# A change to a kernel

A Trainium2 kernel in Tile for eight cores. Each change is traced through the code before it is run; then its result is given, and at the end why.

## The inputs

From the reference program:

~~~python
kernel_name = 'mk_seq_preln_d2_jaxref_r8_9781be'
~~~

The reference program's inputs, by name, type and shape, before any split over the cores:

~~~text
L0_attn_x: bfloat16 [8, 256, 128]
L0_attn_Wqa: bfloat16 [128, 64]
L0_attn_Wqb: bfloat16 [64, 128]
L0_attn_Wkva: bfloat16 [128, 32]
L0_attn_Wkvb: bfloat16 [32, 64]
L0_attn_Wout: bfloat16 [128, 128]
L0_attn_bout: bfloat16 [128]
L0_ffn_W1: bfloat16 [8, 128, 512]
L0_ffn_b1: bfloat16 [8, 512]
L0_ffn_W2: bfloat16 [8, 512, 128]
L0_ffn_b2: bfloat16 [8, 128]
L0_ffn_gate_W: bfloat16 [128, 8]
L0_ffn_shared_W: bfloat16 [128, 128]
L0_ffn_shared_b: bfloat16 [128]
L0_ffn_gamma: bfloat16 [128]
L0_ffn_beta: bfloat16 [128]
L1_attn_norm_w: bfloat16 [128]
L1_attn_Wq: bfloat16 [128, 128]
L1_attn_Wk: bfloat16 [128, 128]
L1_attn_Wv: bfloat16 [128, 128]
L1_attn_Wo: bfloat16 [128, 128]
L1_attn_Wu: bfloat16 [128, 128]
L1_ffn_gate_w: bfloat16 [128, 8]
L1_ffn_gate_b: bfloat16 [8]
L1_ffn_w1: bfloat16 [8, 128, 512]
L1_ffn_b1: bfloat16 [8, 512]
L1_ffn_w2: bfloat16 [8, 512, 128]
L1_ffn_b2: bfloat16 [8, 128]
~~~

## The kernel

This version passes the check below. Parts that the changes do not touch are left out, as marked.

~~~python
import numpy as np
import ml_dtypes
from contextlib import ExitStack
import concourse.bass as bass
import concourse.tile as tile
from concourse import mybir
F32 = mybir.dt.float32
BF = mybir.dt.bfloat16
ALU = mybir.AluOpType
AF = mybir.ActivationFunctionType
AX = mybir.AxisListType
P = 128
def input_shard_spec():
    return {"L0_attn_x": (("core_a", "core_b", "hbm"), None, None)}
def _const_bf():
    i = np.arange(P)
    maskq = np.where(i[None, :] > i[:, None], -30000.0, 0.0)
    same = (i[:, None] // 32) == (i[None, :] // 32)
# ... lines 19 to 23 left out
    perm = np.zeros((P, 2, 2, P))
# ... lines 25 to 50 left out
def kernel(tc, ins, outs):
    nc = tc.nc
    V, S, G, T, SY = nc.vector, nc.scalar, nc.gpsimd, nc.tensor, nc.sync
# ... lines 54 to 57 left out
    cb_d = nc.inline_tensor(cb_np, name="cbf")
# ... lines 59 to 62 left out
    with tc.tile_pool(name="sb", bufs=1) as sb, tc.tile_pool(name="wk", bufs=2) as wk, es:
        made = {}
        def st(shape, dt, name):
            if name not in made:
                made[name] = sb.tile(shape, dt, name=name)
            return made[name]
# ... lines 69 to 73 left out
        def phase(**tags):
            close_phase()
            ph_["n"] += 1
            ph_["stack"] = ExitStack()
            ph_["ps"] = ph_["stack"].enter_context(
                tc.tile_pool(name=f"ps{ph_['n']}", bufs=1, space=bass.MemoryType.PSUM, reuse_waits="tile"))
            ph_["tags"] = tags
        def bank(name, tag="b", dt=F32):
            return ph_["ps"].tile([P, 512 if dt == F32 else 1024], dt, name=name, tag=tag, bufs=ph_["tags"][tag])
        es.enter_context(tc.manual_schedule(engines={ET.Activation, ET.PE, ET.DVE}))
        es.callback(close_phase)
        phase(b=8)
# ... lines 86 to 99 left out
        f0_gate = st([P, 8], BF, "f0_gate")
# ... lines 101 to 106 left out
        rows = st([1, 128 + 8], BF, "rows")
        SY.dma_start(out=rows[:, 0:128], in_=ins["L0_ffn_shared_b"][:].unsqueeze(0))
        SY.dma_start(out=rows[:, 128:136], in_=ins["L1_ffn_gate_b"][:].unsqueeze(0))
        W1, W2, B2 = [], [], []
# ... lines 111 to 115 left out
        lw = st([P, 5, P], BF, "lw")
        nw = st([P, 1], BF, "nw")
# ... lines 118 to 130 left out
        SY.dma_start(out=nw[:], in_=ins["L1_attn_norm_w"][:].unsqueeze(1))
        f1_gate = st([P, 8], BF, "f1_gate")
        SY.dma_start(out=f1_gate[:], in_=ins["L1_ffn_gate_w"][:, :])
# ... lines 134 to 140 left out
        G.memset(onesb[:], 1.0)
        ones = onesb[0:1, :]
        identt = st([P, P], BF, "identt")
        G.affine_select(out=identt[:], in_=onesb[:], pattern=[[-1, P]], compare_op=ALU.is_equal, fill=0.0,
                        base=0, channel_multiplier=1)
        ident = identt[:]
        keep = st([P, P], BF, "keep")
# ... lines 148 to 153 left out
        S.preload_act_table_set("natural_log_exp_and_others")
        def stats_a(x, i, name):
            mv = st([P, 2, 2], F32, name + "mv")
            b6 = wk.tile([P, 6], F32, name=f"{name}b6{i}", tag="b6", bufs=4)
            V.bn_stats(out=b6[:], in_=x[:, i, :])
            V.bn_aggr(out=mv[:, i, :], in_=b6[:])
            return mv
        def rsqrt(mv, i, name, scale=1.0, bias=None):
            rs = st([P, 2], F32, name + "rs")
            ln_ = wk.tile([P, 1], F32, name=f"{name}ln{i}", tag="ln_", bufs=4)
            S.activation(out=ln_[:], in_=mv[:, i, 1:2], func=AF.Ln, scale=scale, bias=eps5 if bias is None else bias)
            S.activation(out=rs[:, i:i + 1], in_=ln_[:], func=AF.Exp, scale=-0.5)
            return rs
        def warm(n, tag="b"):
            ph_["w"] = ph_.get("w", 0) + 1
            d = bank(f"warm{ph_['w']}", tag)
            for _ in range(n):
                T.matmul(d[:], lhsT=ident, rhs=W1[0][:, 0, :], start=True, stop=True, skip_group_check=True)
        def transposes(name, srcs, tag="b"):
            pt = bank(name, tag, BF)
            for k, s_ in enumerate(srcs):
                T.transpose(out=pt[:, k * P:(k + 1) * P], in_=s_, identity=ident)
            return pt
        qb = st([P, 2, 16, 32], BF, "qb")
        kb = st([P, 2, 4, 32], BF, "kb")
        wc = st([96, 352], BF, "wc")
        vau = st([P, 2, 4, 9], BF, "vau")
        V.memset(wc[:], 0.0)
        V.memset(qb[:], 0.0)
        G.memset(kb[:], 0.0)
        G.memset(kb[:, :, :, 24:25], 1.0)
# ... lines 185 to 190 stand in the diff
        S.copy(out=xT[:], in_=pxt[:, 0:256])
        pw = bank("pw")
        T.matmul(pw[:, 0:96], lhsT=ident, rhs=wa[:], start=True, stop=False)
        T.matmul(pw[:, 0:96], lhsT=negj[:], rhs=wa[:], start=False, stop=True)
        wah = st([P, 96], BF, "wah")
        wal = st([P, 96], BF, "wal")
# ... lines 197 to 201 left out
        G.tensor_copy(out=qd, in_=q4)
        G.tensor_copy(out=wc[64:96, 128:160].rearrange("p (g d) -> p g d", g=4), in_=k4[:, :, :, 0])
        G.tensor_copy(out=wc[64:96, 320:352].rearrange("p (g d) -> p g d", g=4), in_=k4[:, :, :, 1])
        V.tensor_copy(out=wah[:], in_=pw[:, 0:96])
        V.tensor_copy(out=qsd[:, :, :, 0::2], in_=q4[:, :, :, 1::2])
        V.tensor_tensor(out=wal[:], in0=pw[:, 0:96], in1=wah[:], op=ALU.subtract)
        V.tensor_copy(out=qsd[:, :, :, 1::2], in_=q4[:, :, :, 0::2])
        V.tensor_copy(out=ksd[:, :, 0::2], in_=k4[:, :, 1::2, 0])
        V.tensor_copy(out=ksd[:, :, 1::2], in_=k4[:, :, 0::2, 0])
        pqa = bank("pqa")
# ... lines 212 to 217 left out
        V.tensor_copy(out=qah[:], in_=pqa[0:96, 0:256])
        V.tensor_tensor(out=qal[:], in0=pqa[0:96, 0:256], in1=qah[:], op=ALU.subtract)
# ... lines 220 to 223 left out
        for i in range(2):
            V.tensor_scalar(out=cst[:, i, :], in0=cf[:, 16 * i:16 * i + 16], scalar1=rs0[:, i:i + 1], scalar2=None, op0=ALU.mult)
        for i in range(2):
            pq = bank(f"pq{i}")
            pqs.append(pq)
            T.matmul(pq[:, 0:352], lhsT=qah[:, i * P:(i + 1) * P], rhs=wc[:], start=True, stop=False)
            T.matmul(pq[:, 0:352], lhsT=qal[:, i * P:(i + 1) * P], rhs=wc[:], start=False, stop=True)
        def rope_mul(i):
            V.tensor_tensor(
                out=rot[:, i].rearrange("p c (h d) -> p c h d", d=8),
                in0=pqs[i][:, 0:320].rearrange("p (c h d) -> p c h d", c=2, d=8),
                in1=cst[:, i, :].rearrange("p (c d) -> p c d", c=2).unsqueeze(2).to_broadcast([P, 2, 20, 8]),
                op=ALU.mult)
        def rope_add(i):
            V.tensor_tensor(out=rr[:, i], in0=rot[:, i, 0, :], in1=rot[:, i, 1, :], op=ALU.add)
            rq = rr[:, i, 0:128].rearrange("p (h d) -> p h d", d=8)
            rk = rr[:, i, 128:160].rearrange("p (h d) -> p h d", d=8)
            S.copy(out=kb[:, i, :, 0:16].rearrange("p h (c d) -> p h c d", c=2),
                   in_=rk.unsqueeze(2).to_broadcast([P, 4, 2, 8]))
            S.copy(out=qb[:, i, :, 0:24].rearrange("p h (c d) -> p h c d", c=3)[:, :, 0::2, :],
                   in_=rq.unsqueeze(2).to_broadcast([P, 16, 2, 8]))
            S.activation(out=vau[:, i, :, 0:8], in_=pqs[i][:, 320:352].rearrange("p (g d) -> p g d", g=4),
                         func=AF.Copy, scale=rs0[:, i:i + 1])
            return rq, rk
        def low_terms(i, rq, rk):
            V.tensor_tensor(out=kb[:, i, :, 16:24], in0=rk, in1=kb[:, i, :, 0:8], op=ALU.subtract)
            V.tensor_tensor(out=qb[:, i, :, 8:16], in0=rq, in1=qb[:, i, :, 0:8], op=ALU.subtract)
# ... lines 251 to 258 left out
        def q_transpose(name, with_k):
            pts = [bank(f"{name}{jj}", "b", BF) for jj in range(2)]
            pkt = bank(name + "k", "b", BF) if with_k else None
            for i in range(2):
                if with_k:
                    T.transpose(out=pkt[:, i * P:(i + 1) * P], in_=kb[:, i].rearrange("p g c -> p (g c)"), identity=ident)
                for j in range(4):
                    T.transpose(out=pts[j // 2][:, (j % 2) * 256 + i * P:(j % 2) * 256 + (i + 1) * P],
                                in_=qb[:, i, 4 * j:4 * j + 4, :].rearrange("p g c -> p (g c)"), identity=ident)
            if with_k:
                V.tensor_copy(out=kT[:], in_=pkt[:, 0:256])
            for jj in range(2):
                (S.copy if jj else V.tensor_copy)(
                    out=qT[:, 2 * jj:2 * jj + 2], in_=pts[jj][:, 0:512].rearrange("p (j t) -> p j t", j=2))
        q_transpose("qTp", True)
        xp = st([P, 2, P], F32, "xp")
        for i in range(2):
            G.tensor_tensor(out=xp[:, i, :], in0=x0[:, i, :], in1=boutb[:], op=ALU.add)
        x1 = st([P, 2, P], F32, "x1")
        flag = st([1, 1], mybir.dt.int32, "flag")
        def attn0(check):
            phase(po=2, s=6)
            pos = [bank(f"po{i}", "po") for i in range(2)]
            o_ps = [po[:, 0:144].rearrange("p (h d) -> p h d", d=9) for po in pos]
            units = [(p, g) for p in range(3) for g in range(4)]
            pTs, masks = {}, {}
            def scores(u):
                p, g = u
                s2 = bank(f"s{p}{g}", "s")
                r = slice(32 * g, 32 * g + 32)
# ... lines 289 to 293 left out
                pT = pTs[u] = wk.tile([P, 512], BF, name=f"pT{p}{g}", tag="pT", bufs=12)
                S.activation(out=pT[:], in_=s2[:], func=AF.Exp, scale=float(8 ** -0.5))
                if p < 2:
                    v_ = pT[:].rearrange("p (j i t) -> p j i t", j=2, i=2)[:, :, 0, :]
                else:
                    v_ = pT[:].rearrange("p (j t) -> p j t", j=4)
# ... lines 300 to 306 stand in the diff
                first = u == (0, 0)
                for jj in range(2 if p < 2 else 4):
                    h = 4 * g + jj + (2 * p if p < 2 else 0)
                    if p < 2:
                        b = 2 * jj * P
                        T.matmul(o_ps[0][:, h, :], lhsT=pT[:, b:b + P], rhs=vau[:, 0, g, :],
                                 start=first and jj == 0, stop=True, skip_group_check=True)
                        T.matmul(o_ps[1][:, h, :], lhsT=pT[:, b + P:b + 256], rhs=vau[:, 0, g, :],
                                 start=first and jj == 0, stop=False, skip_group_check=True)
                    else:
# ... lines 317 to 334 stand in the diff
                px[i] = bank(f"px{i}", "s")
                T.matmul(px[i][:, 0:P], lhsT=oT[:, i, :], rhs=wout[:], start=True, stop=True)
            def residual(i):
                V.tensor_tensor(out=x1[:, i, :], in0=px[i][:, 0:P], in1=xp[:, i, :], op=ALU.add)
            U = units
            for k in range(6):
                scores(U[k])
            for k in range(0, 12, 2):
                mask(U[k])
                if k == 8:
                    finish(0)
                mask(U[k + 1])
# ... lines 347 to 349 left out
                    scores(U[k + 6])
                    scores(U[k + 7])
                if k == 8:
                    project(0)
            residual(0)
# ... lines 355 to 362 stand in the diff
            ok = st([P, 2, 32], F32, "ok")
            rs_ = rsum[:].rearrange("p i h -> p (i h)")
            V.tensor_scalar(out=ok[:, 0], in0=rs_, scalar1=1e-30, scalar2=None, op0=ALU.is_gt)
# ... lines 366 to 374 stand in the diff
            maskb = c_("maskq").unsqueeze(1).to_broadcast([P, 4, P])
            for kind, (qi, ki) in enumerate([(0, 0), (1, 1), (1, 0)]):
                for g in range(4):
                    sc = bank(f"sc{kind}{g}")
                    r = slice(32 * g, 32 * g + 24)
                    o = sc[:].rearrange("p (j k) -> p j k", j=4)
                    if kind < 2:
                        T.matmul(o, lhsT=ident, rhs=maskb, start=True, stop=False, skip_group_check=True)
                    for j in range(4):
                        T.matmul(o[:, j, :], lhsT=qT[r, j, qi * P:(qi + 1) * P], rhs=kT[r, ki * P:(ki + 1) * P],
                                 start=(kind == 2), stop=True, skip_group_check=True)
                    V.tensor_reduce(out=mx[:, kind, g, :], in_=o, axis=AX.X, op=ALU.max)
            qb4 = qb[:].rearrange("p i (j g) c -> p i g j c", g=4)
            V.tensor_scalar(out=qb4[:, 0, :, :, 24], in0=mx[:, 0], scalar1=-1.0, scalar2=None, op0=ALU.mult)
            V.tensor_tensor(out=mx[:, 1], in0=mx[:, 1], in1=mx[:, 2], op=ALU.max)
# ... lines 390 to 396 stand in the diff
            hT = st([P, 256], BF, f"hT{l}")
            hlT = st([P, 256], BF, f"hlT{l}")
            rs = st([P, 2], F32, f"f{l}rs")
            def evict(dst, pt, i):
                if l == 0:
                    V.tensor_copy(out=dst[:, i * P:(i + 1) * P], in_=pt[:, 0:P])
                else:
                    V.tensor_copy(out=dst[:].rearrange("p (q m) -> p q m", q=2)[:, :, 64 * i:64 * i + 64],
                                  in_=pt[:, 0:P].rearrange("p (m q) -> p q m", q=2))
            def norm(i):
                m_, r_ = mv[:, i, 0:1], rs[:, i:i + 1]
                V.tensor_scalar(out=hh[:, i, :], in0=x[:, i, :], scalar1=m_, scalar2=r_, op0=ALU.subtract, op1=ALU.mult)
                G.tensor_scalar(out=hf[:, i, :], in0=x[:, i, :], scalar1=m_, scalar2=r_, op0=ALU.subtract, op1=ALU.mult)
                G.tensor_tensor(out=hl[:, i, :], in0=hf[:, i, :], in1=hh[:, i, :], op=ALU.subtract)
# ... lines 411 to 417 stand in the diff
                S.preload_act_table_set("gelu_and_others")
            evict(hT, transposes(f"ph{l}0", [hh[:, 0, :]], "y"), 0)
            norm(1)
# ... lines 421 to 460 stand in the diff
                py = bank(f"py{l}{e}{i}", "y")
                for c in range(4):
                    T.matmul(py[:, 0:P], lhsT=hs[c // 2][:, c % 2, i * P:(i + 1) * P], rhs=W2[l][:, e, c, :],
# ... lines 464 to 486 stand in the diff
                    pb1 = bank("pb1", "h", BF)
                    for l in range(2):
# ... lines 489 to 534 stand in the diff
            for i in range(2):
                rs = rsqrt(mv, i, "o")
            def scaled(i):
                V.scalar_tensor_tensor(out=x2[:, i], in0=acc[:, i], scalar=mv[:, i, 0:1], in1=gb[:, 0, :],
                                       op0=ALU.subtract, op1=ALU.mult)
            def added(i):
                V.scalar_tensor_tensor(out=x2[:, i], in0=x2[:, i], scalar=rs[:, i:i + 1], in1=x1b[:, i],
                                       op0=ALU.mult, op1=ALU.add)
            return x2, scaled, added
# ... lines 544 to 556 stand in the diff
            mv = stats_a(x2, 0, "c")
            added(1)
            stats_a(x2, 1, "c")
            for i in range(2):
                rx = rsqrt(mv, i, "cx", 1.0 + 1e-6, eps11)
            for i in range(2):
                rz = rsqrt(mv, i, "c")
            pts = []
# ... lines 565 to 576 stand in the diff
            va2 = st([P, 2, 16, 9], BF, "va2")
# ... lines 578 to 584 stand in the diff
                exs.append(ex)
# ... lines 586 to 614 stand in the diff
                    if n < 4:
                        m = 32 * (n + 1)
                        T.matmul(o, lhsT=pqk[0:m, 0, 128:256], rhs=vflat[0][0:m], start=True, stop=True)
                    else:
# ... lines 619 to 666 stand in the diff
                                   scalar=float(128 ** -0.5), in1=cf[:, 32:50].rearrange("p (i n) -> p i n", i=2)[:, :, 0:8],
                                   op0=ALU.mult, op1=ALU.add)
            lm = st([P, 2], F32, "lm")
# ... lines 670 to 684 stand in the diff
                G.tensor_tensor(out=xg[:, i], in0=z[:, i], in1=x2[:, i], op=ALU.add)
            gT = st([8, 256], BF, "gT")
            ao = st([P, 2, P], BF, "ao")
            aoT = st([P, 2, P], BF, "aoT")
# ... lines 689 to 722 stand in the diff
                             rhs=gT[:, i * P:(i + 1) * P], start=True, stop=True)
                S.copy(out=pgs[:, a:b, :].rearrange("p n t -> p (n t)"), in_=pG[:, 0:(b - a) * P])
                return i, a, b
# ... lines 726 to 776 stand in the diff
        rv = nc.values_load(flag[0:1, 0:1], min_val=0, max_val=P)
        with tc.If(rv < P):
            row_max()
            ffn1(*attn1(*ffn0(*attn0(False), False)))
            close_phase()
        every = st([P, 8, 256], BF, "every")
        with tc.collective(replica_groups=[list(range(8))], shared_outs=[every[:]], sems=1) as cc:
            (recv,) = cc.sems
            inc = cc.remote_dma_broadcast_einops(every[:], mine[:].rearrange("p i d -> p (i d)"), remote_sem=recv,
                                                 repeat="R p f -> S p R f")
            cc.wait_inc(recv, inc, acquire=[every[:]])
        SY.dma_start(out=out.rearrange("b (p q) d -> p b (q d)", q=2), in_=every[:])
~~~

## The check

Each version is built for the chip and then run in the instruction-level simulator with its race detector on. The run must end, and the outputs must be finite and agree with the reference within bounds. A version can fail by a data race, a semaphore race, a deadlock, NaN or inf, wrong values, a read of memory that it has not written, or a refusal by the build. The simulator fills memory that was never written with NaN and refuses most reads of bytes that still belong to an earlier tile. Tile gives a tile its slot at its first write; tiles of one tag take their slots in the order in which the code first writes them, while other ready work may be reordered; a deadlock over slots is found when the kernel is built. The race detector takes semaphore waits and drains, with what follows from them, as order. Queue order serves between TensorE's matmuls and transposes, except in the row-tile case below; on another engine it does not order a compute instruction's write after an earlier compute instruction's read, whatever the distance. It also counts as data races, when nothing orders them, two engines on one PSUM bank and 32-partition quadrant, reads included; two matmuls from different row tiles of one tiling mode into one bank and quadrant; and two Pool instructions in which different Q7 cores both read or both write the same 16 partitions, the cores being counted from each operand's start partition. A wait on an engine's compute instruction covers its earlier compute instructions. Most reads of SBUF or PSUM bytes last written under another tensor's name are refused, padding included.

## Change 1, to the kernel above

~~~diff
--- before.py
+++ after.py
@@ -185,6 +185,9 @@
         G.memset(vau[:], 1.0)
         G.affine_select(out=keep[:], in_=onesb[:], pattern=[[1, P]], compare_op=ALU.is_ge, fill=0.0,
                         base=0, channel_multiplier=-1)
+        keep64 = st([P, 64], BF, "keep64")
+        for h in range(2):
+            G.tensor_copy(out=keep64[64 * h:64 * h + 64, :], in_=keep[64 * h:64 * h + 64, 64 * h:64 * h + 64])
         pxt = transposes("pxt", [x0[:, 0, :], x0[:, 1, :]])
         xT = st([P, 256], BF, "xT")
         mv0 = [stats_a(x0, i, "a") for i in range(2)][0]
@@ -300,7 +303,11 @@
                 masks[u] = (v_, 2 if p < 2 else 4)
             def mask(u):
                 v_, n = masks[u]
-                V.tensor_tensor(out=v_, in0=v_, in1=keep[:].unsqueeze(1).to_broadcast([P, n, P]), op=ALU.mult)
+                kp = keep[:].unsqueeze(1).to_broadcast([P, n, P])
+                if check:
+                    V.tensor_tensor(out=v_, in0=v_, in1=kp, op=ALU.mult)
+                else:
+                    V.scalar_tensor_tensor(out=v_, in0=v_, scalar=1e30, in1=kp, op0=ALU.min, op1=ALU.mult)
             def values(u):
                 p, g = u
                 pT = pTs[u]
@@ -317,18 +324,14 @@
                         T.matmul(o_ps[1][:, h, :], lhsT=pT[:, jj * P:(jj + 1) * P], rhs=vau[:, 1, g, :],
                                  start=False, stop=True, skip_group_check=True)
             rsum = st([P, 2, 16], F32, "rsum")
-            rec = st([P, 2, 16], F32, "rec")
             ob = st([P, 2, P], BF, "ob")
             oT = st([P, 2, P], BF, "oT")
             px = [None, None]
             mv = [None]
             def finish(i):
-                V.reciprocal(out=rec[:, i, :], in_=o_ps[i][:, :, 8])
+                V.reciprocal(out=rsum[:, i, :], in_=o_ps[i][:, :, 8])
                 V.tensor_tensor(out=ob[:, i, :].rearrange("p (h d) -> p h d", d=8), in0=o_ps[i][:, :, 0:8],
-                                in1=rec[:, i, :].unsqueeze(2).to_broadcast([P, 16, 8]), op=ALU.mult)
-            def save_sum(i):
-                if check:
-                    V.tensor_copy(out=rsum[:, i, :], in_=o_ps[i][:, :, 8])
+                                in1=rsum[:, i, :].unsqueeze(2).to_broadcast([P, 16, 8]), op=ALU.mult)
             def project(i):
                 pt = transposes(f"pot{i}", [ob[:, i, :]], "s")
                 (V.tensor_copy if i else S.copy)(out=oT[:, i, :], in_=pt[:, 0:P])
@@ -355,8 +358,6 @@
             mv = stats_a(x1, 0, "f0")
             finish(1)
             project(1)
-            save_sum(0)
-            save_sum(1)
             return mv, residual
         def sums_ok():
             rsum = made["rsum"]
@@ -366,9 +367,11 @@
             V.scalar_tensor_tensor(out=ok[:, 1], in0=rs_, scalar=1e30, in1=ok[:, 0], op0=ALU.is_lt, op1=ALU.mult)
             okb = st([P, 1], BF, "okb")
             V.tensor_reduce(out=okb[:], in_=ok[:, 1], axis=AX.X, op=ALU.min)
-            pf = bank("pfl", "y")
+            return okb
+        def count_ok(okb):
+            pf = bank("pfl", "m")
             T.matmul(pf[0:1, 0:1], lhsT=okb[:], rhs=onesb[:, 0:1], start=True, stop=True)
-            V.tensor_copy(out=flag[:], in_=pf[0:1, 0:1])
+            return pf
         def row_max():
             phase(b=8)
             mx = st([P, 3, 4, 4], F32, "mx")
@@ -390,7 +393,7 @@
             V.tensor_scalar(out=qb4[:, 1, :, :, 24], in0=mx[:, 1], scalar1=-1.0, scalar2=None, op0=ALU.mult)
             q_transpose("qTm", False)
         b1T = st([P, 2, 32], F32, "b1T")
-        def ffn_front(l, x, gate_w, mv, residual, fill):
+        def ffn_front(l, x, gate_w, mv, residual, fill, after_gate):
             hh = st([P, 2, P], BF, f"hh{l}")
             hl = st([P, 2, P], BF, f"hl{l}")
             hf = st([P, 2, P], F32, f"hf{l}")
@@ -411,7 +414,7 @@
             rsqrt(mv, 0, f"f{l}")
             norm(0)
             residual(1)
-            phase(y=2, h=6)
+            phase(y=2, h=5, m=1)
             stats_a(x, 1, f"f{l}")
             rsqrt(mv, 1, f"f{l}")
             if l == 0:
@@ -421,40 +424,47 @@
             fill()
             evict(hT, transposes(f"ph{l}1", [hh[:, 1, :]], "y"), 1)
             early = [ffn_w1(l, hT, 0)]
-            early.append(ffn_w1(l, hT, 1))
             for i in range(2):
                 evict(hlT, transposes(f"pl{l}{i}", [hl[:, i, :]], "y"), i)
-            pg = bank(f"pg{l}", "y")
-            lg = pg[:, 0:16].rearrange("p (i e) -> p i e", i=2)
-            for i in range(2):
-                c = slice(i * P, (i + 1) * P)
-                T.matmul(lg[:, i], lhsT=hT[:, c], rhs=gate_w[:], start=True, stop=False)
-                if l == 1:
-                    T.matmul(lg[:, i], lhsT=ones, rhs=rows[:, 128:136], start=False, stop=False)
-                T.matmul(lg[:, i], lhsT=hlT[:, c], rhs=gate_w[:], start=False, stop=True)
             top = st([P, 2, 8], F32, f"top{l}")
             lgs = st([P, 2, 8], F32, f"lgs{l}")
-            V.tensor_copy(out=lgs[:], in_=lg)
-            for i in range(2):
-                V.max(out=top[:, i, :], in_=lgs[:, i])
+            def gate():
+                pg = bank(f"pg{l}", "m")
+                lg = pg[:, 0:16].rearrange("p (i e) -> p i e", i=2)
+                for i in range(2):
+                    c = slice(i * P, (i + 1) * P)
+                    T.matmul(lg[:, i], lhsT=hT[:, c], rhs=gate_w[:], start=True, stop=False)
+                    if l == 1:
+                        T.matmul(lg[:, i], lhsT=ones, rhs=rows[:, 128:136], start=False, stop=False)
+                    T.matmul(lg[:, i], lhsT=hlT[:, c], rhs=gate_w[:], start=False, stop=True)
+                V.tensor_copy(out=lgs[:], in_=lg)
+                for i in range(2):
+                    V.max(out=top[:, i, :], in_=lgs[:, i])
+                after_gate(lgs, top)
+            early.append(ffn_w1(l, hT, 1, gate))
             return hT, lgs, top, early
-        def ffn_w1(l, hT, e):
-            hs = []
-            for a in range(2):
-                hE = wk.tile([P, 2, 256], BF, name=f"hE{l}{e}{a}", tag="hE", bufs=8)
-                pH = bank(f"pH{l}{e}{a}", "h")
+        def ffn_w1(l, hT, e, mid=None):
+            hs = [wk.tile([P, 2, 256], BF, name=f"hE{l}{e}{a}", tag="hE", bufs=8) for a in range(2)]
+            pHs = [None, None]
+            def mm(a):
+                pHs[a] = bank(f"pH{l}{e}{a}", "h")
                 for k in range(2):
                     c = 2 * a + k
-                    T.matmul(pH[:, k * 256:(k + 1) * 256], lhsT=W1[l][:, e, c * P:(c + 1) * P], rhs=hT[:], start=True, stop=True)
+                    T.matmul(pHs[a][:, k * 256:(k + 1) * 256], lhsT=W1[l][:, e, c * P:(c + 1) * P], rhs=hT[:], start=True, stop=True)
+            def act(a):
                 for k in range(2):
                     b = b1T[:, l, 4 * e + 2 * a + k:4 * e + 2 * a + k + 1]
-                    if l == 0 or a == 0 or e % 2 == 0:
-                        S.activation(out=hE[:, k, :], in_=pH[:, k * 256:(k + 1) * 256],
-                                     func=AF.Gelu if l == 0 else AF.Relu, bias=b)
+                    o = pHs[a][:, k * 256:(k + 1) * 256]
+                    if l == 0 or a == 0 or e < 3:
+                        S.activation(out=hs[a][:, k, :], in_=o, func=AF.Gelu if l == 0 else AF.Relu, bias=b)
                     else:
-                        V.tensor_scalar(out=hE[:, k, :], in0=pH[:, k * 256:(k + 1) * 256], scalar1=b, scalar2=0.0,
-                                        op0=ALU.add, op1=ALU.max)
-                hs.append(hE)
+                        V.tensor_scalar(out=hs[a][:, k, :], in0=o, scalar1=b, scalar2=0.0, op0=ALU.add, op1=ALU.max)
+            mm(0)
+            mm(1)
+            act(0)
+            if mid is not None:
+                mid()
+            act(1)
             return hs
         def ffn_w2(l, e, hs, comb, acc, dst):
             for i in range(2):
@@ -464,23 +474,32 @@
                              start=(c == 0), stop=(c == 3))
                 V.scalar_tensor_tensor(out=dst[:, i, :], in0=py[:, 0:P], scalar=comb[:, i, e:e + 1],
                                        in1=acc[:, i, :], op0=ALU.mult, op1=ALU.add)
-        def ffn_experts(l, hT, early, comb, acc, dst, hooks):
+        def ffn_experts(l, hT, early, comb, first, acc, dst, hooks):
             hs = list(early)
             for e in range(8):
-                ffn_w2(l, e, hs[e], comb, acc, dst if e == 7 else acc)
+                ffn_w2(l, e, hs[e], comb, first if e == 0 else acc, dst if e == 7 else acc)
                 if len(hs) < 8:
                     hs.append(ffn_w1(l, hT, len(hs)))
-                if e in hooks:
-                    hooks[e]()
-        def comb_T(l, comb):
+                for h in hooks.get(e, ()):
+                    h()
+        def b2_hooks(l, comb, acc):
             cbf = st([P, 2, 8], BF, f"cbf{l}")
-            V.tensor_copy(out=cbf[:], in_=comb[:])
-            pt = bank(f"pct{l}", "y", BF)
-            for i in range(2):
-                T.transpose(out=pt[0:8, i * P:(i + 1) * P], in_=cbf[:, i, :], identity=ident)
             cT = st([8, 256], BF, f"cT{l}")
-            V.tensor_copy(out=cT[:], in_=pt[0:8, 0:256])
-            return cT
+            t = {}
+            def a():
+                V.tensor_copy(out=cbf[:], in_=comb[:])
+            def b():
+                t["p"] = bank(f"pct{l}", "m", BF)
+                for i in range(2):
+                    T.transpose(out=t["p"][0:8, i * P:(i + 1) * P], in_=cbf[:, i, :], identity=ident)
+            def c():
+                V.tensor_copy(out=cT[:], in_=t["p"][0:8, 0:256])
+                t["b"] = bank(f"pb{l}", "m")
+                for i in range(2):
+                    T.matmul(t["b"][:, i * P:(i + 1) * P], lhsT=cT[:, i * P:(i + 1) * P], rhs=B2[l][:], start=True, stop=True)
+            def d():
+                V.tensor_tensor(out=acc[:], in0=acc[:], in1=t["b"][:, 0:256].rearrange("p (i d) -> p i d", i=2), op=ALU.add)
+            return {0: [a], 1: [b], 2: [c], 3: [d]}
         def ffn0(mv, residual, first):
             def fill():
                 if first:
@@ -489,46 +508,55 @@
                         T.transpose(out=pb1[:, l * 32:(l + 1) * 32], in_=b1s[:, l, :], identity=ident[0:32, 0:32])
                     S.copy(out=b1T[:].rearrange("p l c -> p (l c)"), in_=pb1[:, 0:64])
                 warm(3, "h")
-            hT, lg, top, early = ffn_front(0, x1, f0_gate, mv, residual, fill)
             dl = st([P, 2], F32, "dl")
             th = st([P, 2], F32, "th")
             w2m = st([P, 2], F32, "w2m")
             comb = st([P, 2, 8], F32, "comb0")
             m1 = st([P, 2, 8], F32, "m1")
             m2 = st([P, 2, 8], F32, "m2")
-            V.tensor_tensor(out=dl[:], in0=top[:, :, 0], in1=top[:, :, 1], op=ALU.subtract)
-            S.activation(out=th[:], in_=dl[:], func=AF.Tanh, scale=0.5)
-            psh = bank("psh", "y")
+            def after_gate(lg, top):
+                V.tensor_tensor(out=dl[:], in0=top[:, :, 0], in1=top[:, :, 1], op=ALU.subtract)
+                S.activation(out=th[:], in_=dl[:], func=AF.Tanh, scale=0.5)
+                for i in range(2):
+                    V.tensor_scalar(out=m2[:, i], in0=lg[:, i], scalar1=top[:, i, 1:2], scalar2=None, op0=ALU.is_ge)
+                V.tensor_scalar(out=w2m[:], in0=th[:], scalar1=-0.5, scalar2=0.5, op0=ALU.mult, op1=ALU.add)
+                for i in range(2):
+                    V.tensor_scalar(out=m1[:, i], in0=lg[:, i], scalar1=top[:, i, 0:1], scalar2=th[:, i:i + 1],
+                                    op0=ALU.is_ge, op1=ALU.mult)
+                for i in range(2):
+                    V.scalar_tensor_tensor(out=comb[:, i], in0=m1[:, i], scalar=w2m[:, i:i + 1], in1=m2[:, i],
+                                           op0=ALU.add, op1=ALU.mult)
+            hT, lg, top, early = ffn_front(0, x1, f0_gate, mv, residual, fill, after_gate)
+            psh = bank("psh", "m")
             for i in range(2):
                 T.matmul(psh[:, i * P:(i + 1) * P], lhsT=hT[:, i * P:(i + 1) * P], rhs=f0_sw[:], start=True, stop=False)
                 T.matmul(psh[:, i * P:(i + 1) * P], lhsT=ones, rhs=rows[:, 0:128], start=False, stop=True)
             sh = st([P, 2, P], F32, "sh")
+            shh = st([P, 2, P], F32, "shh")
             S.activation(out=sh[:].rearrange("p i d -> p (i d)"), in_=psh[:, 0:256], func=AF.Gelu)
+            V.tensor_scalar(out=shh[:], in0=sh[:], scalar1=0.5, scalar2=None, op0=ALU.mult)
             early.append(ffn_w1(0, hT, 2))
-            for i in range(2):
-                V.tensor_scalar(out=m2[:, i], in0=lg[:, i], scalar1=top[:, i, 1:2], scalar2=None, op0=ALU.is_ge)
-            V.tensor_scalar(out=w2m[:], in0=th[:], scalar1=-0.5, scalar2=0.5, op0=ALU.mult, op1=ALU.add)
-            for i in range(2):
-                V.tensor_scalar(out=m1[:, i], in0=lg[:, i], scalar1=top[:, i, 0:1], scalar2=th[:, i:i + 1],
-                                op0=ALU.is_ge, op1=ALU.mult)
-            for i in range(2):
-                V.scalar_tensor_tensor(out=comb[:, i], in0=m1[:, i], scalar=w2m[:, i:i + 1], in1=m2[:, i],
-                                       op0=ALU.add, op1=ALU.mult)
-            cT = comb_T(0, comb)
-            pb = bank("pb0", "y")
-            for i in range(2):
-                T.matmul(pb[:, i * P:(i + 1) * P], lhsT=cT[:, i * P:(i + 1) * P], rhs=B2[0][:], start=True, stop=True)
             acc = st([P, 2, P], F32, "acc0")
-            V.scalar_tensor_tensor(out=acc[:], in0=sh[:], scalar=0.5, in1=pb[:, 0:256].rearrange("p (i d) -> p i d", i=2),
-                                   op0=ALU.mult, op1=ALU.add)
             x1b = st([P, 2, P], F32, "x1b")
             for i in range(2):
                 G.tensor_tensor(out=x1b[:, i], in0=x1[:, i], in1=gb[:, 1, :], op=ALU.add)
-            def lw_transposes():
-                plw = transposes("plw", [lw[:, k, :] for k in range(5)], "y")
-                V.tensor_copy(out=lwT[:].rearrange("p k d -> p (k d)"), in_=plw[:, 0:640])
-                V.tensor_copy(out=nwf[:], in_=nw[:])
-            ffn_experts(0, hT, early, comb, acc, acc, {2: sums_ok, 3: lw_transposes} if first else {})
+            hooks = b2_hooks(0, comb, acc)
+            if first:
+                t = {}
+                def sums():
+                    t["ok"] = sums_ok()
+                def count():
+                    t["pf"] = count_ok(t["ok"])
+                def store():
+                    V.tensor_copy(out=flag[:], in_=t["pf"][0:1, 0:1])
+                def lw_t():
+                    t["lw"] = transposes("plw", [lw[:, k, :] for k in range(5)], "m")
+                def lw_out():
+                    V.tensor_copy(out=lwT[:].rearrange("p k d -> p (k d)"), in_=t["lw"][:, 0:640])
+                    V.tensor_copy(out=nwf[:], in_=nw[:])
+                for k, f in [(0, sums), (3, count), (4, store), (4, lw_t), (5, lw_out)]:
+                    hooks.setdefault(k, []).append(f)
+            ffn_experts(0, hT, early, comb, shh, acc, acc, hooks)
             S.preload_act_table_set("natural_log_exp_and_others")
             x2 = st([P, 2, P], F32, "x2")
             mv = [stats_a(acc, i, "o") for i in range(2)][0]
@@ -544,13 +572,12 @@
         lwT = st([P, 5, P], BF, "lwT")
         nwf = st([P, 1], F32, "nwf")
         def attn1(x2, scaled, added):
-            phase(b=8)
+            phase(a=4, b=3, l=1)
             z = st([P, 2, P], F32, "z")
             zb = st([P, 2, P], BF, "zb")
             xn = st([P, 2, P], BF, "xn")
             zT = st([P, 2, P], BF, "zT")
             xnT = st([P, 2, P], BF, "xnT")
-            mr = st([P, 2], F32, "mr")
             scaled(0)
             added(0)
             scaled(1)
@@ -565,12 +592,12 @@
             for i in range(2):
                 V.tensor_scalar(out=xn[:, i], in0=x2[:, i], scalar1=mv[:, i, 0:1], scalar2=rx[:, i:i + 1],
                                 op0=ALU.subtract, op1=ALU.mult)
-                pts.append(transposes(f"pxn{i}", [xn[:, i]]))
-            V.scalar_tensor_tensor(out=mr[:], in0=mv[:, :, 0], scalar=-1.0, in1=rz[:], op0=ALU.mult, op1=ALU.mult)
+                pts.append(transposes(f"pxn{i}", [xn[:, i]], "a"))
             for i in range(2):
                 V.tensor_scalar(out=xnT[:, i], in0=pts[i][:, 0:P], scalar1=nwf[:, 0:1], scalar2=None, op0=ALU.mult)
             for i in range(2):
-                S.activation(out=zb[:, i], in_=x2[:, i], func=AF.Identity, scale=rz[:, i:i + 1], bias=mr[:, i:i + 1])
+                V.tensor_scalar(out=zb[:, i], in0=x2[:, i], scalar1=mv[:, i, 0:1], scalar2=rz[:, i:i + 1],
+                                op0=ALU.subtract, op1=ALU.mult)
                 G.tensor_scalar(out=z[:, i], in0=x2[:, i], scalar1=mv[:, i, 0:1], scalar2=rz[:, i:i + 1],
                                 op0=ALU.subtract, op1=ALU.mult)
             pqk = st([P, 2, 256], BF, "pqk")
@@ -578,7 +605,7 @@
             G.memset(va2[:], 1.0)
             pps, exs = [], []
             for i in range(2):
-                pp = bank(f"pp{i}")
+                pp = bank(f"pp{i}", "a")
                 pps.append(pp)
                 T.matmul(pp[:, 0:384], lhsT=xnT[:, i], rhs=lwT[:, 0:3].rearrange("p k d -> p (k d)"), start=True, stop=True)
                 ex = wk.tile([P, 256], F32, name=f"ex{i}", tag="ex")
@@ -586,29 +613,33 @@
                 S.activation(out=ex[:], in_=pp[:, 0:256], func=AF.Exp)
             for i in range(2):
                 S.copy(out=va2[:, i, :, 0:8], in_=pps[i][:, 256:384].rearrange("p (h d) -> p h d", d=8))
-            pzt = transposes("pzt", [zb[:, 0], zb[:, 1]])
-            pm = bank("pm")
+            pzt = transposes("pzt", [zb[:, 0], zb[:, 1]], "b")
+            pm = bank("pm", "l")
             for i in range(2):
                 T.matmul(pm[:, 4 * i:4 * i + 4], lhsT=zb[:, i], rhs=c_("seg"), start=True, stop=True)
                 T.matmul(pm[:, 128 + i * P:128 + (i + 1) * P], lhsT=c_("cum"), rhs=zb[:, i], start=True, stop=True)
+            S.copy(out=zT[:].rearrange("p i t -> p (i t)"), in_=pzt[:, 0:256])
+            mst = st([P, 8], BF, "mst")
             for i in range(2):
                 V.tensor_scalar(out=exs[i][:], in0=exs[i][:], scalar1=1.0, scalar2=None, op0=ALU.min)
                 V.scalar_tensor_tensor(out=pqk[:, i], in0=pps[i][:, 0:256], scalar=0.0, in1=exs[i][:], op0=ALU.max, op1=ALU.add)
-            mst = st([P, 8], BF, "mst")
-            V.tensor_copy(out=mst[:], in_=pm[:, 0:8])
+                if i == 0:
+                    V.tensor_copy(out=mst[:], in_=pm[:, 0:8])
             qTf = st([P, 2, P], BF, "qTf")
             kTf = st([P, 2, P], BF, "kTf")
             qm = st([P, 2, 4, P], BF, "qm")
             hmv = c_("hm").rearrange("p (j t) -> p j t", j=4)
             vflat = [va2[:, i].rearrange("p h d -> p (h d)") for i in range(2)]
+            sbr = st([P, 7, 144], BF, "sbr")
             sbk = st([P, 7, 144], BF, "sbk")
             def qk_transposes(i):
-                pt = transposes(f"pqt{i}", [pqk[:, i, 0:P], pqk[:, i, P:256]])
-                V.tensor_tensor(out=qm[:, i], in0=pt[:, 0:P].unsqueeze(1).to_broadcast([P, 4, P]), in1=hmv, op=ALU.mult)
-                S.copy(out=kTf[:, i], in_=pt[:, P:256])
-                S.copy(out=qTf[:, i], in_=pt[:, 0:P])
+                ptq = transposes(f"ptq{i}", [pqk[:, i, 0:P]], "b")
+                ptk = transposes(f"ptk{i}", [pqk[:, i, P:256]], "b")
+                V.tensor_tensor(out=qm[:, i], in0=ptq[:, 0:P].unsqueeze(1).to_broadcast([P, 4, P]), in1=hmv, op=ALU.mult)
+                S.copy(out=kTf[:, i], in_=ptk[:, 0:P])
+                S.copy(out=qTf[:, i], in_=ptq[:, 0:P])
             def states(q):
-                pst = bank(f"pst{q}")
+                pst = bank(f"pst{q}", "b")
                 nn = 3 if q < 2 else 1
                 for n in range(3 * q, 3 * q + nn):
                     o = pst[:, (n % 3) * 144:(n % 3) * 144 + 144]
@@ -619,48 +650,52 @@
                         m = 32 * (n - 3)
                         T.matmul(o, lhsT=pqk[:, 0, 128:256], rhs=vflat[0], start=True, stop=False)
                         T.matmul(o, lhsT=pqk[0:m, 1, 128:256], rhs=vflat[1][0:m], start=False, stop=True)
-                return pst
-            def states_out(q, pst):
+                S.copy(out=sbr[:, 3 * q:3 * q + nn, :].rearrange("p n c -> p (n c)"), in_=pst[:, 0:nn * 144])
+            def states_out(q):
                 nn = 3 if q < 2 else 1
-                V.tensor_tensor(out=sbk[:, 3 * q:3 * q + nn, :],
-                                in0=pst[:, 0:nn * 144].rearrange("p (n c) -> p n c", n=nn),
+                V.tensor_tensor(out=sbk[:, 3 * q:3 * q + nn, :], in0=sbr[:, 3 * q:3 * q + nn, :],
                                 in1=c_("blk").unsqueeze(1).to_broadcast([P, nn, 144]), op=ALU.mult)
+            aT = [wk.tile([P, 2, 4, 64], BF, name=f"aT{g}", tag="aT", bufs=4) for g in range(4)]
+            pas = {}
+            def lin_scores():
+                for g in range(4):
+                    pas[g] = bank(f"pa{g}", "a")
+                for i in range(2):
+                    for h in range(2):
+                        t = slice(64 * h, 64 * h + 64)
+                        for g in range(4):
+                            r = slice(32 * g, 32 * g + 32)
+                            T.matmul(pas[g][t, i * 256:i * 256 + 256].rearrange("p (j t) -> p j t", j=4),
+                                     lhsT=kTf[r, i, t], rhs=qm[r, i, :, t], start=True, stop=True,
+                                     skip_group_check=True)
+            def lin_mask(g, direct):
+                k64 = keep64[:].unsqueeze(1).to_broadcast([P, 8, 64])
+                dst = aT[g][:].rearrange("p i j t -> p (i j) t")
+                src = pas[g][:].rearrange("p (x t) -> p x t", t=64)
+                if not direct:
+                    S.copy(out=dst, in_=src)
+                    src = dst
+                V.tensor_tensor(out=dst, in0=src, in1=k64, op=ALU.mult)
             qk_transposes(0)
-            ps0 = states(0)
-            S.copy(out=zT[:].rearrange("p i t -> p (i t)"), in_=pzt[:, 0:256])
+            states(0)
             qk_transposes(1)
-            aT = [[wk.tile([P, 4, P], BF, name=f"aT{i}{g}", tag="aT", bufs=8) for g in range(4)] for i in range(2)]
-            keepb = keep[:].unsqueeze(1).to_broadcast([P, 4, P])
-            def lin_scores(i):
-                for g in range(4):
-                    pa = bank(f"pa{i}{g}")
-                    r = slice(32 * g, 32 * g + 32)
-                    T.matmul(pa[:], lhsT=kTf[r, i, :], rhs=qm[r, i].rearrange("p j t -> p (j t)"), start=True, stop=True)
-                    dst = aT[i][g]
-                    pv = pa[:].rearrange("p (j t) -> p j t", j=4)
-                    if g % 2:
-                        S.copy(out=dst[:], in_=pv)
-                        G.affine_select(out=dst[:], in_=dst[:], pattern=[[0, 4], [1, P]], compare_op=ALU.is_ge,
-                                        fill=0.0, base=0, channel_multiplier=-1)
-                    else:
-                        V.tensor_tensor(out=dst[:], in0=pv, in1=keepb, op=ALU.mult)
-            lin_scores(0)
-            pu = bank("pu")
+            lin_scores()
+            pu = bank("pu", "b")
             for i in range(2):
                 T.matmul(pu[:, i * P:(i + 1) * P], lhsT=zT[:, i], rhs=lwT[:, 4], start=True, stop=True)
             T.matmul(pu[:, 256:264], lhsT=lw[:, 4, :], rhs=mst[:], start=True, stop=True)
             wst = st([P, 8], BF, "wst")
+            ub = st([P, 2, P], F32, "ub")
             V.tensor_copy(out=wst[:], in_=pu[:, 256:264])
-            ub = st([P, 2, P], F32, "ub")
             S.copy(out=ub[:].rearrange("p i d -> p (i d)"), in_=pu[:, 0:256])
-            states_out(0, ps0)
-            ps1 = states(1)
+            states(1)
+            lin_mask(0, True)
             L = st([P, 2, 9], F32, "L")
             scr = st([P, 2, P], F32, "scr")
-            pl = bank("plg")
+            pl = bank("plg", "b")
             for i in range(2):
                 T.matmul(pl[:, 8 * i:8 * i + 8], lhsT=zT[:, i], rhs=wst[:], start=True, stop=True)
-                V.tensor_tensor_reduce(out=scr[:, i], in0=pm[:, 128 + i * P:128 + (i + 1) * P], in1=ub[:, i],
+                V.tensor_tensor_reduce(out=scr[:, i], in0=ub[:, i], in1=pm[:, 128 + i * P:128 + (i + 1) * P],
                                        scale=cf[:, 50 + i:51 + i], scalar=0.0, op0=ALU.mult, op1=ALU.add,
                                        accum_out=L[:, i, 8:9])
             V.scalar_tensor_tensor(out=L[:, :, 0:8], in0=pl[:, 0:16].rearrange("p (i n) -> p i n", i=2),
@@ -670,15 +705,16 @@
             V.tensor_reduce(out=lm[:], in_=L[:], axis=AX.X, op=ALU.max)
             V.tensor_tensor(out=L[:], in0=L[:], in1=lm[:].unsqueeze(2).to_broadcast([P, 2, 9]), op=ALU.subtract)
             S.activation(out=L[:], in_=L[:], func=AF.Exp)
-            states_out(1, ps1)
-            ps2 = states(2)
-            lin_scores(1)
+            lin_mask(1, False)
+            states(2)
+            states_out(0)
             V.tensor_reduce(out=lm[:], in_=L[:], axis=AX.X, op=ALU.add)
-            V.reciprocal(out=lm[:], in_=lm[:])
+            rec = st([P, 2], F32, "rec")
+            V.reciprocal(out=rec[:], in_=lm[:])
             gbf = st([P, 2, 8], BF, "gbf")
-            V.tensor_tensor(out=gbf[:], in0=L[:, :, 0:8], in1=lm[:].unsqueeze(2).to_broadcast([P, 2, 8]), op=ALU.mult)
+            V.tensor_tensor(out=gbf[:], in0=L[:, :, 0:8], in1=rec[:].unsqueeze(2).to_broadcast([P, 2, 8]), op=ALU.mult)
             gcur = st([P, 2], F32, "gcur")
-            V.tensor_tensor(out=gcur[:], in0=L[:, :, 8], in1=lm[:], op=ALU.mult)
+            V.tensor_tensor(out=gcur[:], in0=L[:, :, 8], in1=rec[:], op=ALU.mult)
             xg = st([P, 2, P], F32, "xg")
             for i in range(2):
                 G.tensor_scalar(out=z[:, i], in0=z[:, i], scalar1=gcur[:, i:i + 1], scalar2=None, op0=ALU.mult)
@@ -689,34 +725,40 @@
             den = st([P, 2, 16], F32, "den")
             pn = [None, None]
             def lin_values(i):
-                pn[i] = bank(f"pn{i}")
+                pn[i] = bank(f"pn{i}", "b")
                 num = pn[i][:, 0:144]
-                if i == 1:
-                    T.matmul(num, lhsT=qTf[:, 1, :], rhs=sbk[:, 3, :], start=True, stop=False, skip_group_check=True)
-                for g in (0, 2, 1, 3):
-                    for j in range(4):
-                        h = 4 * g + j
-                        T.matmul(num[:, 9 * h:9 * h + 9], lhsT=aT[i][g][:, j, :], rhs=va2[:, i, h, :], start=(i == 0),
-                                 stop=True, skip_group_check=True)
+                for h in range(2):
+                    t = slice(64 * h, 64 * h + 64)
+                    inter = 2 * (2 * i + h) - 1
+                    if inter > 0:
+                        T.matmul(num[t, :], lhsT=qTf[:, i, t], rhs=sbk[:, inter, :], start=True, stop=False,
+                                 skip_group_check=True)
+                    for g in range(4):
+                        for j in range(4):
+                            c = 4 * g + j
+                            T.matmul(num[t, 9 * c:9 * c + 9], lhsT=aT[g][t, i, j, :], rhs=va2[t, i, c, :],
+                                     start=(inter < 0), stop=True, skip_group_check=True)
             def lin_out(i):
                 nv = pn[i][:, 0:144].rearrange("p (h d) -> p h d", d=9)
                 V.tensor_scalar(out=den[:, i], in0=nv[:, :, 8], scalar1=1e-6, scalar2=None, op0=ALU.add)
                 V.reciprocal(out=den[:, i], in_=den[:, i])
-                V.tensor_scalar(out=den[:, i], in0=den[:, i], scalar1=gcur[:, i:i + 1], scalar2=None, op0=ALU.mult)
                 V.tensor_tensor(out=ao[:, i].rearrange("p (h d) -> p h d", d=8), in0=nv[:, :, 0:8],
                                 in1=den[:, i].unsqueeze(2).to_broadcast([P, 16, 8]), op=ALU.mult)
-                pt = transposes(f"pat{i}", [ao[:, i]])
+            def ao_out(i):
+                pt = transposes(f"pat{i}", [ao[:, i]], "b")
                 S.copy(out=aoT[:, i], in_=pt[:, 0:P])
             pgt = bank("pgt", "b", BF)
             for i in range(2):
                 T.transpose(out=pgt[0:8, i * P:(i + 1) * P], in_=gbf[:, i, :], identity=ident)
+            lin_mask(2, True)
             V.tensor_copy(out=gT[:], in_=pgt[0:8, 0:256])
+            lin_mask(3, False)
             lin_values(0)
             pgs = st([P, 10, P], BF, "pgs")
             pg_sb = st([P, 10, P], BF, "pg_sb")
             order = [(0, n) for n in range(3)] + [(1, n) for n in range(7)]
             def gate_rows(i, a, b):
-                pG = bank(f"pG{a}")
+                pG = bank(f"pG{a}", "a")
                 for k in range(a, b):
                     n = order[k][1]
                     T.matmul(pG[:, (k - a) * P:(k - a + 1) * P], lhsT=sel[:, n * P:(n + 1) * P],
@@ -726,51 +768,62 @@
             def gated(i, a, b):
                 V.tensor_tensor(out=pg_sb[:, a:b, :], in0=pgs[:, a:b, :],
                                 in1=qTf[:, i].unsqueeze(1).to_broadcast([P, b - a, P]), op=ALU.mult)
+            states_out(1)
             r0_ = gate_rows(0, 0, 3)
-            lin_out(0)
-            states_out(2, ps2)
-            gated(*r0_)
             r1_ = gate_rows(1, 3, 7)
             r2_ = gate_rows(1, 7, 10)
             lin_values(1)
+            states_out(2)
+            lin_out(0)
+            gated(*r0_)
             gated(*r1_)
+            lin_out(1)
             gated(*r2_)
+            ao_out(0)
             x3 = st([P, 2, P], F32, "x3")
-            pxo = [bank(f"pxo{i}") for i in range(2)]
+            t3 = st([P, 2, P], F32, "t3")
+            pxo = [bank(f"pxo{i}", "a") for i in range(2)]
             def project(i, a, b):
+                o = pxo[i][:, 0:P]
                 for k in range(a, b):
                     n = order[k][1]
-                    T.matmul(pxo[i][:, 0:P], lhsT=pg_sb[:, k, :],
-                             rhs=sbk[:, n, :].rearrange("p (h d) -> p h d", d=9)[:, :, 0:8], start=(k == a), stop=False)
-                T.matmul(pxo[i][:, 0:P], lhsT=aoT[:, i], rhs=lwT[:, 3], start=False, stop=True)
+                    T.matmul(o, lhsT=pg_sb[:, k, :],
+                             rhs=sbk[:, n, :].rearrange("p (h d) -> p h d", d=9)[:, :, 0:8], start=(k == a), stop=(k == b - 1))
+            def attend(i):
+                T.matmul(pxo[i][:, P:256], lhsT=aoT[:, i], rhs=lwT[:, 3], start=True, stop=True)
             def residual(i):
-                V.tensor_tensor(out=x3[:, i], in0=pxo[i][:, 0:P], in1=xg[:, i], op=ALU.add)
+                V.tensor_tensor(out=t3[:, i], in0=pxo[i][:, 0:P], in1=xg[:, i], op=ALU.add)
+                V.scalar_tensor_tensor(out=x3[:, i], in0=pxo[i][:, P:256], scalar=gcur[:, i:i + 1], in1=t3[:, i],
+                                       op0=ALU.mult, op1=ALU.add)
             project(0, 0, 3)
-            lin_out(1)
+            attend(0)
+            ao_out(1)
             residual(0)
             mv3 = stats_a(x3, 0, "f1")
             project(1, 3, 10)
+            attend(1)
             return x3, mv3, residual
         mine = st([P, 2, P], BF, "mine")
         def ffn1(x3, mv, residual):
             x3b = st([P, 2, P], BF, "x3b")
             acc = st([P, 2, P], F32, "acc1")
-            hT, lg, top, early = ffn_front(1, x3, f1_gate, mv, residual, lambda: warm(3, "h"))
-            G.tensor_copy(out=x3b[:], in_=x3[:])
+            x3p = st([P, 2, P], F32, "x3p")
             mask = st([P, 2, 8], F32, "mask1")
-            for i in range(2):
-                V.tensor_scalar(out=mask[:, i], in0=lg[:, i], scalar1=top[:, i, 1:2], scalar2=None, op0=ALU.is_ge)
+            def after_gate(lg, top):
+                for i in range(2):
+                    V.tensor_scalar(out=mask[:, i], in0=lg[:, i], scalar1=top[:, i, 1:2], scalar2=None, op0=ALU.is_ge)
+            def fill():
+                G.tensor_copy(out=x3b[:], in_=x3[:])
+                warm(3, "h")
+            hT, lg, top, early = ffn_front(1, x3, f1_gate, mv, residual, fill, after_gate)
             perm = c_("perm").rearrange("p (a q m) -> p a q m", a=2, q=2)
+            pb = bank("pperm", "m")
+            for q in range(2):
+                for a in range(2):
+                    T.matmul(pb[:, q * P:(q + 1) * P], lhsT=perm[:, a, q, :], rhs=x3b[:, a, :], start=(a == 0), stop=(a == 1))
+            V.tensor_copy(out=x3p[:], in_=pb[:, 0:256].rearrange("p (i d) -> p i d", i=2))
             early.append(ffn_w1(1, hT, 2))
-            cT = comb_T(1, mask)
-            pb = bank("pb1", "y")
-            for q in range(2):
-                o = pb[:, q * P:(q + 1) * P]
-                for a in range(2):
-                    T.matmul(o, lhsT=perm[:, a, q, :], rhs=x3b[:, a, :], start=(a == 0), stop=False)
-                T.matmul(o, lhsT=cT[:, q * P:(q + 1) * P], rhs=B2[1][:], start=False, stop=True)
-            V.tensor_copy(out=acc[:], in_=pb[:, 0:256].rearrange("p (i d) -> p i d", i=2))
-            ffn_experts(1, hT, early, mask, acc, mine, {})
+            ffn_experts(1, hT, early, mask, x3p, acc, mine, b2_hooks(1, mask, acc))
         mvr = attn0(True)
         ffn1(*attn1(*ffn0(*mvr, True)))
         close_phase()
~~~

### Trace

1. Hunks in order.
- Setup: adds `keep64` [P,64] bf16, filled by two Pool copies.
- `mask`: `scalar_tensor_tensor` when `check` is false.
- attn0: `rec` goes, `rsum` holds the reciprocal, `save_sum` goes.
- `sums_ok` is split, and its bank moves to tag `m`.
- ffn: tags become y=2, h=5, m=1; the gate becomes a callback inside `ffn_w1`; bias B2 moves to hooks; the accumulator starts from `first`.
- ffn0: `shh`, hooks.
- attn1: tags a=4, b=3, l=1; `sbr`; 64-wide causal blocks; `gcur` applied in the residual; `t3`.
- ffn1: `x3p`, permutation bank on `m`.

2. `keep64`. `keep` is written by Pool `affine_select` over 128 partitions; the h=1 copy reads partitions 64–127 with cores counted from 64, so different cores wrote those bytes. Is that read ordered? It is a read after a write that Tile tracks, and the skill's Pool section demands a completion wait, which Tile generates. The two copies touch partitions 0–63 and 64–127, so no bytes are shared by different cores. No other printed Pool instruction reads `keep` now that the `affine_select` on `aT` is gone. The shape is legal: 64 partitions, same start on both sides.

3. attn0. `finish(i)` writes `rsum[:, i]` and then multiplies by it on the same engine; both halves are written before `sums_ok`. The test is > 1e-30 and < 1e30 on the reciprocal: a sum of 0 gives inf and fails, an infinite sum gives 0 and fails, and NaN fails the comparisons. The meaning is kept. The new min with 1e30 is SBUF only, with both inputs starting at partition 0.

4. Tag `m`, one bank, ffn0. Tiles in order: pg0, psh, pct0, pb0, pfl, plw. Readers: `lgs` copy before psh; Gelu of psh before `ffn_experts`; hook c copies pct before allocating pb; at e=3 the list is [d, count], so d reads pb before pfl is written; at e=4 [store, lw_t] reads pfl before plw; e=5 reads plw. Every reader precedes the next writer in program order, so no slot cycle forms. In ffn1: pg1, pperm (copied to `x3p`), pct1, pb1, each read before the next. `hooks.setdefault` at e=0 gives [a, sums], with no bank.

5. Tag `h`, five banks. First trip: pb1, a warm bank, pH00, pH01, pH10; pH11 needs one of these released, and pb1's `S.copy` stands earlier. With `mid`, PE order is mm(0), mm(1), gate matmuls; ACT order is act(0), Tanh, act(1). Tanh waits for VectorE, which waits for the gate matmuls, and these do not need act(1). No loop.

6. `hE`, eight slots. Three early experts fill six; e=0 consumes expert 0, then expert 3 fills slots 7 and 8; e=1 consumes expert 1 and expert 4 takes expert 0's slots, whose `ffn_w2` is already issued. The last, expert 7, comes after `ffn_w2` of e=4. It closes by that order.

7. Accumulator. At e=0, `in1=first` and `out=acc`, so `acc` is written before hook d at e=3 adds B2. For ffn0, `shh` = 0.5·sh replaces the old seed. For ffn1, `x3p` comes from the permutation matmuls, start at a=0, stop at a=1; `x3b` is copied in `fill`, after `residual(1)`. At e=7 `mine` receives the sum, which includes B2. The sums equal the old ones.

8. attn1 tag `a`: pxn0, pxn1, pp0, pp1, pa0–3, pG0, pG3, pG7, pxo0, pxo1. pa2 needs pp0's readers (exp, va2, pqk), all earlier. pG0, pG3, pG7 need `lin_mask` 0, 1, 2, earlier; pxo0 needs mask 3, pxo1 needs the copy of pG0. Fine.

9. Tag `b`, three: pzt, ptq0, ptk0, pst0, ptq1, ptk1, pu, pst1, plg, pst2, pgt, pn0, pn1, pat0, pat1. pst0 needs the `zT` copy, now moved ahead; pst2 needs `wst` and `ub`; pn0 needs plg's reader; pn1 needs pst2's `sbr` copy; pat0 needs the `gT` copy; pat1 needs `lin_out(0)`. All earlier. `pm` on `l` is alone.

10. `lin_scores`. Could different row tiles meet in one bank? Bank pas[g] only receives row tile 32g, with outputs at partitions 0 or 64. Each `start=True` clears bits, not data, and nothing accumulates. i × h covers all 128 partitions and 512 columns, so `lin_mask` reads no unwritten word.

11. `lin_values`. h=0 uses rows 0–63 into quadrants 0 and 1; h=1 uses rows 64–127 into quadrants 2 and 3. No two 64-row tiles share a quadrant. The K=128 `inter` matmul precedes 64-row ones in the same bytes: is that across row tiles? It spans all rows, in another tiling mode, and the skill's TensorE page has matmuls start and complete in program order. Indices: inter = 1, 3, 5 for chunks 1, 2, 3; state n covers 32(n+1) keys, so 64, 128, 192. That matches. For i=0, h=0, every column group has start. At h=1 the `inter` start clears only quadrants 2 and 3, and the following matmuls add.

12. States: `sbr` is copied in `states(q)`, masked in `states_out(q)`. `states_out(0)` precedes `lin_values(0)` (state 1), `states_out(1)` precedes `lin_values(1)` (3, 5), `states_out(2)` precedes `project(1)` (6).

13. Residual: `gcur` scaled the attention rows before; `gcur * pxo[P:256] + t3` is the same by row. `attend` starts only after the project group in that bank has stopped, so its clear harms nothing. One PSUM input per instruction. `rec` [P,2] is now the only tile of that name. SBUF: about 5 KiB of new tiles against 4 KiB less in `aT`. Small.

14. No fault found. The riskiest access is the mixed-size PE tiling in `lin_values`, closed by `t` being used for both rows and output partitions. Lines left out (q4, k4, constants) are untouched. The forecast is a pass.

Verdict before the run: it passes the check (chance of passing: 77 in 100).

### Result

The version passed the check.

## Why change 1 passed

A near version deadlocked:

~~~text
concourse.bass_interp.DeadlockException: Deadlock detected!
Tile pu_829 (needed by I-847, InstMatmult from kernel.py::680) is waiting for a slot of tag 'l' of pool 'ps4' (bufs=1); all of that tag's slots are held by pm_796.
If the tiles on a line above must be live at the same time, raise bufs= for their tag or give some of them another tag.
Core 0, ins I-848, InstMatmult from kernel.py::680 deadlocked waiting for instruction I-847, InstMatmult from kernel.py::680 to start in instruction I-848
Core 0, ins I-849, InstMatmult from kernel.py::681 deadlocked waiting for instruction I-848, InstMatmult from kernel.py::680 to start in instruction I-849
[cut]
~~~

From that version to this one (the hunks that bear on the fault; 7 others are left out):

~~~diff
--- before.py
+++ after.py
@@ -674,11 +679,10 @@
             qk_transposes(0)
             states(0)
-            pu = bank("pu", "l")
             qk_transposes(1)
-            lin_scores(0)
+            lin_scores()
+            pu = bank("pu", "b")
             for i in range(2):
                 T.matmul(pu[:, i * P:(i + 1) * P], lhsT=zT[:, i], rhs=lwT[:, 4], start=True, stop=True)
             T.matmul(pu[:, 256:264], lhsT=lw[:, 4, :], rhs=mst[:], start=True, stop=True)
-            lin_scores(1)
             wst = st([P, 8], BF, "wst")
             ub = st([P, 2, P], F32, "ub")
~~~

The tightest place is the one-bank tag `l` in attn1, from `phase(a=4, b=3, l=1)`. `pm = bank("pm", "l")` stays live until its last reader, the `tensor_tensor_reduce` with `in1=pm[:, 128 + i * P:128 + (i + 1) * P]`. That instruction also reads `ub`, which `S.copy` fills from `pu[:, 0:256]`. So `pm` can be released only after `pu` has been written and copied out.

The near version had `pu = bank("pu", "l")`. `pu` then needed the slot of `pm`, while the last reader of `pm` needed `pu`: a cycle. The message says this: `pu_829` "is waiting for a slot of tag 'l'", "all of that tag's slots are held by pm_796".

This version has `pu = bank("pu", "b")`, which leaves `pm` alone on `l`. On `b`, with three slots, `pu` is the seventh tile and takes the slot of `pst0`, whose only reader, the `S.copy` into `sbr` inside `states(0)`, comes earlier and needs nothing from `pu`.

The deciding rule, that a tag's slots are held until the tile's last access, comes from the message and the check's slot rule. The near fault yields no program, so it reaches no chip.

The trace in hindsight. Step 9 decided it: its `b` order places `pu` behind `pst0`, and "`pm` on `l` is alone" is the fact that the near version broke. It did not spell out that the last reader of `pm` needs `ub`, hence `pu`. The recount of tags `a`, `b`, `m`, `h` and `hE`, of inter = 1, 3, 5 with 64, 128, 192 keys, and of the SBUF change (about 5.1 KiB added, 4 KiB less in `aT`) agrees. No step's finding proves false here; only an aside in step 2 is wrong, since the removed `affine_select` on `aT` took `in_=dst[:]` and never read `keep`. Step 14 sets the left-out `q4` and `k4` lines aside as untouched. The pass settles, for the checker, the slot orders and the mixed-size tiling of step 11; the chip was not run.

To carry over. When a change splits PSUM tiles over tags with few slots, check for each tile on a one-slot tag whether the last read of the tile holding the slot depends, even through an SBUF copy, on the tile that waits for it.
